# A change to a kernel

A Trainium2 kernel in raw Bass. Each change is traced through the code before it is run; then its result is given, and at the end why.

## The inputs

From the reference program:

~~~python
kernel_name = 'mk_audio_tower_d2_tok_audfeat512_r4_4d01a3'
~~~

The reference program's inputs, by name, type and shape:

~~~text
x: float32 [16, 750, 128]
L0_tok_kernel: float32 [3, 128, 384]
L0_attn_q_w: float32 [128, 128]
L0_attn_kv_w: float32 [256, 128]
L0_ffn_Wg: float32 [128, 8]
L0_ffn_W1: float32 [8, 128, 256]
L0_ffn_b1: float32 [8, 256]
L0_ffn_W2: float32 [8, 256, 128]
L0_ffn_b2: float32 [8, 128]
L1_attn_W_in: float32 [128, 512]
L1_attn_b_in: float32 [512]
L1_attn_Wq: float32 [64, 32]
L1_attn_Wk: float32 [64, 32]
L1_attn_Wv: float32 [64, 64]
L1_attn_W_out: float32 [512, 128]
L1_attn_b_out: float32 [128]
L1_ffn_gate_w: float32 [8, 128]
L1_ffn_gate_b: float32 [8]
L1_ffn_sw1: float32 [2, 512, 128]
L1_ffn_sb1: float32 [2, 512]
L1_ffn_sw2: float32 [2, 128, 512]
L1_ffn_sb2: float32 [2, 128]
L1_ffn_rw1: float32 [8, 512, 128]
L1_ffn_rb1: float32 [8, 512]
L1_ffn_rw2: float32 [8, 128, 512]
L1_ffn_rb2: float32 [8, 128]
~~~

## The kernel

This version passes the check below. Parts that the changes do not touch are left out, as marked.

~~~python
from contextlib import ExitStack
import concourse.bass as bass
from concourse import mybir
F32 = mybir.dt.float32
F32R = mybir.dt.float32r
ALU = mybir.AluOpType
ACT = mybir.ActivationFunctionType
AX = mybir.AxisListType
P = 128
B = 16
T_IN = 750
WINDOW = 3
# ... lines 13 to 28 left out
def at_least(k, low):
    return not isinstance(k, int) or k >= low
# ... lines 31 to 69 left out
def weights_and_statistics(nc, g, jobs, tag, taken):
# ... lines 71 to 78 left out
    with ExitStack() as ctx:
        sem = semaphores(nc, ctx, "_" + tag)
        def sb(name, shape):
            return ctx.enter_context(nc.sbuf_tensor(f"{name}_{tag}", shape, F32))
# ... lines 83 to 94 left out
        with nc.Block() as block:
# ... lines 96 to 103 left out
            def _(pe):
                for j, (hi, lo, view, turned) in enumerate(pieces):
# ... lines 106 to 111 left out
                    for c in range(n):
                        last = pe.transpose(turn[j % RING][0:cols, c, 0:rows], raw[0:rows, j % RING, c, 0:cols],
                                            g.ident[0:rows, 0:rows])
# ... lines 115 to 159 left out
def turn_tiles(pe, g, turn, rows):
    for c, n in enumerate(ROWS):
        last = pe.transpose(turn[:, c // 4, (c % 4) * P:(c % 4) * P + n], rows[0:n, c, :], g.ident[0:n, 0:n])
# ... lines 163 to 169 left out
def constants(nc, ctx, g):
    g.ident = ctx.enter_context(nc.sbuf_tensor("ident", [P, P], F32))
    made = ctx.enter_context(nc.semaphore("ident_zeroed"))
    with nc.Block() as block:
        @block.gpsimd
        def _(pool):
            pool.memset(g.ident[:], 0.0).then_inc(made, 1)
            pool.wait_ge(made, 1)
            pool.affine_select(out=g.ident[:], in_=g.ident[:], compare_op=ALU.not_equal, fill=1.0, base=0,
# ... lines 179 to 182 left out
def quasi_recurrent(nc, g, x, w):
    GATES = 3
    with ExitStack() as ctx:
        def sb(name, shape, dt=F32):
            return ctx.enter_context(nc.sbuf_tensor(name, shape, dt))
# ... lines 188 to 209 left out
        with nc.Block() as block:
# ... lines 211 to 224 left out
            def _(pe):
                def turn(b, slot):
# ... lines 227 to 230 left out
                    for c, n in enumerate(rows_in):
                        last = pe.transpose(turn_in[:, c // 4, (c % 4) * P:(c % 4) * P + n], x_rows[0:n, slot, c, :],
                                            g.ident[0:n, 0:n])
# ... lines 234 to 247 left out
                def turn_back(b, slot):
# ... lines 249 to 251 left out
                    for c, n in enumerate(ROWS):
                        last = pe.transpose(turn_out[0:n, c // 4, (c % 4) * P:(c % 4) * P + P],
                                            hid[:, slot, c * P:c * P + n], g.ident[:, :])
# ... lines 255 to 342 left out
def attention_inputs(nc, g, w, q_parts, k_parts, v_rows):
    SCALE = float(P) ** -0.5
    with ExitStack() as ctx:
        def sb(name, shape, dt=F32):
            return ctx.enter_context(nc.sbuf_tensor(name, shape, dt))
# ... lines 348 to 369 left out
        with nc.Block() as block:
# ... lines 371 to 379 left out
            def _(pe):
                def turn_rows(b, slot):
# ... lines 382 to 384 left out
                    for c, n in enumerate(ROWS):
                        last = pe.transpose(turn[:, c // 4, (c % 4) * P:(c % 4) * P + n], rows[0:n, slot, c, :],
                                            g.ident[0:n, 0:n])
# ... lines 388 to 416 left out
                        act.wait_ge(v_done, b - 1)
                    act.copy(y_hi[:, slot, 0:512], turn[:, 0, :])
                    act.copy(y_hi[:, slot, 512:T], turn[:, 1, 0:T - 512]).then_inc(rounded, 1)
                def keep(b, slot):
                    if at_least(b, 2):
                        act.wait_ge(stored[slot], (b - slot) * (8 * STORES))
                    for j in range(2):
                        act.wait_ge(done[j], b + 1)
                        act.mul(out_hi[j][:, slot, :].rearrange("p (h n) -> p h n", h=2), proj[j][:, :, 0:HALF],
                                SCALE if j == 0 else 1.0).then_inc(hi_done[j], 1)
                    act.wait_ge(v_done, b + 1)
                    if not at_least(b, 1):
                        act.wait_ge(ones_set, 1)
                    for c, n in enumerate(ROWS):
                        last = act.copy(v_out[0:n, slot, :, c, :, 0:DH],
                                        v_proj[0:n, c // 4, (c % 4) * P:(c % 4 + 1) * P]
                                        .rearrange("p (a k d) -> p a k d", a=GROUPS, k=GH))
                    last.then_inc(v_kept, 1)
                def step(b, slot):
                    if before(b, B - 1):
                        round_y(b + 1, 1 - slot)
                    keep(b, slot)
                round_y(0, 0)
                steps(act, B, 2, step)
            @block.vector
            def _(dve):
                def split_y(b, slot):
                    dve.wait_ge(rounded, b + 1)
                    dve.tensor_tensor(y_lo[:, slot, 0:512], turn[:, 0, :], y_hi[:, slot, 0:512].bitcast(F32),
                                      ALU.subtract)
                    dve.tensor_tensor(y_lo[:, slot, 512:T], turn[:, 1, 0:T - 512],
                                      y_hi[:, slot, 512:T].bitcast(F32), ALU.subtract).then_inc(split, 1)
                def low(b, slot):
                    for j in range(2):
                        dve.wait_ge(hi_done[j], b + 1)
                        dve.scalar_tensor_tensor(
                            out=out_lo[j][:, slot, :].rearrange("p (h n) -> p h n", h=2), in0=proj[j][:, :, 0:HALF],
                            scalar=SCALE if j == 0 else 1.0,
                            in1=out_hi[j][:, slot, :].bitcast(F32).rearrange("p (h n) -> p h n", h=2),
                            op0=ALU.mult, op1=ALU.subtract).then_inc(lo_done[j], 1)
                def step(b, slot):
                    if before(b, B - 1):
                        split_y(b + 1, 1 - slot)
                    low(b, slot)
                split_y(0, 0)
                steps(dve, B, 2, step)
            @block.sync
            def _(sp):
                def save(b, slot):
                    asker = (b + B // 2) % B
                    for j, (dram, batch) in enumerate([(q_parts, b), (k_parts, asker)]):
                        sp.wait_ge(lo_done[j], b + 1)
                        for part, src in enumerate([out_hi[j], out_lo[j]]):
                            sp.dma_start(dram[part, bass.ds(batch * P, P), :], src[:, slot, :].bitcast(F32)
                                         ).then_inc(stored[slot], 16)
                    sp.wait_ge(v_kept, b + 1)
                    sp.dma_start(v_rows[bass.ds(asker * GROUPS, GROUPS), :, :].rearrange("g p n -> p g n"),
                                 v_out[:, slot, :, :, :, :].rearrange("p g c k d -> p g (c k d)")
                                 ).then_inc(stored[slot], 16)
                steps(sp, B, 2, save)
                for slot in range(2):
                    sp.wait_ge(stored[slot], 16 * STORES * (B // 2))
def cross_attention(nc, g, w):
    with ExitStack() as ctx:
        q_parts = nc.dram_tensor("q_parts", (2, UNITS * GH * DH, T), F32, kind="Internal").ap()
        k_parts = nc.dram_tensor("k_parts", (2, UNITS * GH * DH, T), F32, kind="Internal").ap()
        v_rows = nc.dram_tensor("v_rows", (UNITS, P, TILES * GH * VCOLS), F32, kind="Internal").ap()
        attention_inputs(nc, g, w, q_parts, k_parts, v_rows)
        def sb(name, shape, dt=F32):
            return ctx.enter_context(nc.sbuf_tensor(name, shape, dt))
        sem = semaphores(nc, ctx)
        SLOTS = 3
        PAIRS = GH // 2
        LOWER = P // 2
        MAX_ROW = 3 * DH
        PAD = TILES * P
        STEPS = 2 * (TILES // 2)
        WIDE_KEYS = 512
        TAIL = T - WIDE_KEYS
        RING = 3
# ... lines 497 to 502 stand in the diff
        probs = sb("probs", [P, 2, 2, GH, HALF])
        part_max = sb("part_max", [P, 2, PAIRS, TILES, 2])
        neg_max = sb("neg_max", [P, GH * TILES])
        max_rows = sb("max_rows", [GH * TILES, P], F32R)
        ones = sb("ones", [1, PAIRS, T])
        o_cols = sb("o_cols", [P, T])
        o_raw = sb("o_raw", [P, TILES, GH, VCOLS])
        o_rows = sb("o_rows", [P, TILES, GH, DH])
        inverse = sb("inverse", [P, TILES, GH, 1])
        score = [ctx.enter_context(nc.psum_tensor(f"score{k}", [P, 2, 512], F32)) for k in range(2)]
        ring = [ctx.enter_context(nc.psum_tensor(f"to_dve{k}", [P, 512], F32)) for k in range(RING)]
        o_sum = ctx.enter_context(nc.psum_tensor("o_sum", [P, 512], F32))
        qk_loaded = [sem(f"qk_loaded{k}") for k in range(SLOTS)]
        v_loaded = [sem(f"v_loaded{k}") for k in range(SLOTS)]
        ones_made, ones_placed, zeroed, padded = sem("ones_made"), sem("ones_placed"), sem("zeroed"), sem("o_padded")
        filled, used = sem("ring_filled"), sem("ring_used")
        negated, row_loaded = sem("negated"), sem("row_loaded")
        tile_filled, tile_used, pv_done = sem("tile_filled"), sem("tile_used"), sem("pv_done")
        o_copied, inverted, divided, added = sem("o_copied"), sem("inverted"), sem("divided"), sem("added")
        QK_LOADS, ROW_LOADS = 12, 2
        def tiles_of(u):
            out = []
            for s in range(STEPS):
                for k in range(GH):
                    out.append(("exp", s, k))
                    if s == 4 and k == 1 and before(u, UNITS - 1):
                        out.append(("max", s, k))
                if s == 2 and at_least(u, 1):
                    out.append(("out", s, GH))
            return out
        PER_UNIT = len(tiles_of(1))
        first_tile = [1]
        for u in range(UNITS):
            first_tile.append(first_tile[-1] + len(tiles_of(u)))
        assert PER_UNIT % 2 == 0 and all(first_tile[u] == u * PER_UNIT for u in range(1, UNITS))
        OUT_LAST = first_tile[UNITS]
        def spot(u, kind, s=0, k=0):
            names = [t if t[0] == "exp" else t[:1] for t in tiles_of(u)]
            at = names.index(("exp", s, k) if kind == "exp" else (kind,))
            if isinstance(u, int):
                return first_tile[u] + at, (first_tile[u] + at) % 2
            return u * PER_UNIT + at, at % 2
        def probe_of(i):
            group, kind = divmod(i, 3)
            j, rest = divmod(group, 2 * (TILES // 2))
            return (j, *divmod(rest, 2), kind)
        def ring_at(u, s, k):
            return u * PROBES + ((STEPS + EARLY) * SHARE + s * SHARE + k)
        def probes_in(u, s):
            ahead, chunk = (1, s + EARLY) if s < STEPS - EARLY else (2, s - (STEPS - EARLY))
            if not before(u, UNITS - ahead):
                return []
            return [(ahead, chunk * SHARE + k, ring_at(u, s, k)) for k in range(SHARE)]
        opening = [(0, i, i) for i in range(PROBES)] + [(1, i, PROBES + i) for i in range(EARLY * SHARE)]
        with nc.Block() as block:
            @block.gpsimd
            def _(pool):
                pool.memset(ones[:, :, :], 1.0).then_inc(ones_made, 1)
                pool.memset(o_raw[96:P, TILES - 1, :, :], 1.0).then_inc(padded, 1)
                for u in range(UNITS):
                    pool.wait_ge(inverted, u + 1)
                    pool.tensor_tensor(o_rows[:, :, :, :], o_raw[:, :, :, 0:DH],
                                       inverse[:, :, :, :].broadcast_to([P, TILES, GH, DH]), ALU.mult
                                       ).then_inc(divided, 1)
                    pool.wait_ge(divided, u + 1)
                    for c0, n, rows in [(0, TILES - 1, P), (TILES - 1, 1, LAST)]:
                        at = (u // GROUPS) * TILES + c0
                        h = g.h[0:rows, at:at + n, :].rearrange("p c (d k) -> p c k d", k=HEADS)[
                            :, :, (u % GROUPS) * GH:(u % GROUPS + 1) * GH, :]
                        last = pool.tensor_tensor(h, h, o_rows[0:rows, c0:c0 + n, :, :], ALU.add)
                    last.then_inc(added, 1)
            @block.sync
            def _(sp):
                def load_qk(u, slot):
                    if at_least(u, SLOTS):
                        sp.wait_ge(tile_filled, u * PER_UNIT - (SLOTS - 1) * PER_UNIT)
                    for stack, dram, parts in [(q_stack, q_parts, (0, 0, 1)), (k_stack, k_parts, (0, 1, 0))]:
                        for r, part in enumerate(parts):
                            heads = dram[part, bass.ds(u * (GH * DH), GH * DH), :].rearrange(
                                "(j k d) n -> k d j n", j=PAIRS, k=2)
                            for k in range(2):
                                at = k * LOWER + r * DH
                                sp.dma_start(stack[slot][at:at + DH, :, 0:T].bitcast(F32), heads[k, :, :, :]
                                             ).then_inc(qk_loaded[slot], 16)
                def load_v(u, slot):
                    if at_least(u, SLOTS):
                        sp.wait_ge(pv_done, u * STEPS - (SLOTS - 1) * STEPS)
                    sp.dma_start(v_sb[slot][:, :, :, :].rearrange("p c k d -> p (c k d)"),
                                 v_rows[bass.ds(u, 1), :, :].rearrange("o p n -> (o p) n")).then_inc(v_loaded[slot], 16)
                def place_row(slot, ready):
                    sp.wait_ge(tile_used, ready)
                    for k in range(2):
                        at = k * LOWER + MAX_ROW
                        sp.dma_start(q_stack[slot][at:at + 1, :, :].bitcast(F32).rearrange("o j (c p) -> o (j c) p", p=P),
                                     max_rows[k * PAIRS * TILES:(k + 1) * PAIRS * TILES, :].bitcast(F32)
                                     ).then_inc(row_loaded, 16)
                def step(u, slot):
                    if before(u, UNITS - 2):
                        load_qk(u + 2, (slot + 2) % SLOTS)
                        load_v(u + 2, (slot + 2) % SLOTS)
                    if before(u, UNITS - 1):
                        place_row((slot + 1) % SLOTS, spot(u, "max")[0] + 1)
                for k in range(2):
                    load_qk(k, k)
                    load_v(k, k)
                sp.wait_ge(ones_made, 1)
                for slot in range(SLOTS):
                    for k in range(2):
                        at = k * LOWER + MAX_ROW
                        sp.dma_start(k_stack[slot][at:at + 1, :, :].bitcast(F32), ones[:, :, :]
                                     ).then_inc(ones_placed, 16)
                place_row(0, 1)
                steps3(sp, UNITS, 2, 3, step)
            @block.tensor
            def _(pe):
                def await_qk(u, slot):
                    if isinstance(u, int):
                        pe.wait_ge(qk_loaded[slot], 16 * QK_LOADS * (u // SLOTS + 1))
                    else:
                        pe.wait_ge(qk_loaded[slot], (u // SLOTS) * (16 * QK_LOADS) + 16 * QK_LOADS)
                def probe(u, slot, item):
                    ahead, i, at = item
                    its_slot = (slot + ahead) % SLOTS
                    j, pair, k, kind = probe_of(i)
                    if i == 0:
                        await_qk(u + ahead, its_slot)
                    if at_least(at, RING):
                        pe.wait_ge(used, at - (RING - 1))
                    rows = slice(k * LOWER, k * LOWER + MAX_ROW)
                    for c, keys, at_col in ([(2 * pair, slice(WIDE_KEYS, T), 0), (2 * pair + 1, slice(WIDE_KEYS, T), TAIL)]
                                            if kind == 2 else [(2 * pair + kind, slice(0, WIDE_KEYS), 0)]):
                        last = pe.matmul(ring[i % RING][0:ROWS[c], at_col:at_col + keys.stop - keys.start],
                                         q_stack[its_slot][rows, j, c * P:c * P + ROWS[c]],
                                         k_stack[its_slot][rows, j, keys], start=True, stop=True)
                    last.then_inc(filled, 1)
                def claim(at):
                    if at_least(at, 2):
                        pe.wait_ge(tile_used, at - 1)
                def score_two(u, slot, s, item):
                    at, tile = spot(u, "exp", s, item)
                    m, j = divmod(item, PAIRS)
                    half, pair = divmod(s, TILES // 2)
                    c = 2 * pair + m
                    claim(at)
                    for k in range(2):
                        rows = slice(k * LOWER, k * LOWER + MAX_ROW + 1)
                        last = pe.matmul(score[tile][0:ROWS[c], k, 0:HALF], k_stack[slot][rows, j, c * P:c * P + ROWS[c]],
                                         q_stack[slot][rows, j, HALVES[half]], start=True, stop=True)
                    last.then_inc(tile_filled, 1)
                def turn_max(unit, at, tile):
                    pe.wait_ge(negated, unit + 1)
                    claim(at)
                    pe.transpose(score[tile][0:GH * TILES, 0, 0:P], neg_max[:, :], g.ident[:, :]).then_inc(tile_filled, 1)
                def turn_out(unit, at, tile):
                    pe.wait_ge(o_copied, unit * 2 + 2)
                    claim(at)
                    for c, n in enumerate(ROWS):
# ... lines 660 to 665 stand in the diff
                    if s == 0 and m == 0:
                        pe.wait_ge(v_loaded[slot], 16 * (u // SLOTS + 1) if isinstance(u, int) else
                                   (u // SLOTS) * 16 + 16)
                    pe.wait_ge(tile_used, spot(u, "exp", s, (m + 1) * PAIRS - 1)[0] + 1)
                    if m == 0 and pair == 0 and (at_least(u, 1) or half):
                        pe.wait_ge(o_copied, u * 2 + half)
                    for head in range(GH):
                        last = pe.matmul(o_sum[head * LANE:head * LANE + VCOLS, 0:HALF],
                                         v_sb[slot][0:ROWS[c], c, head, :], probs[0:ROWS[c], s % 2, m, head, :],
                                         start=(c == 0), stop=(c == TILES - 1))
                    if m == 1:
                        last.then_inc(pv_done, 1)
                def step(u, slot):
                    pe.wait_ge(row_loaded, u * (16 * ROW_LOADS) + 16 * ROW_LOADS)
                    if not at_least(u, 1):
                        pe.wait_ge(ones_placed, 16 * 2 * SLOTS)
                    for s in range(STEPS):
                        todo = probes_in(u, s)
                        def some(n):
                            for item in todo[:n]:
                                probe(u, slot, item)
                            del todo[:n]
                        def sums(m):
                            if s:
# ... lines 690 to 695 stand in the diff
                        some(1)
                        sums(0)
                        if s == 4 and before(u, UNITS - 1):
                            turn_max(u + 1, *spot(u, "max"))
                        score_two(u, slot, s, 2)
                        some(2)
                        score_two(u, slot, s, 3)
                        some(1)
# ... lines 704 to 715 stand in the diff
                turn_out(UNITS - 1, OUT_LAST, OUT_LAST % 2)
            @block.vector
            def _(dve):
                def take(u, item):
                    ahead, i, at = item
                    unit = u + ahead
                    j, pair, k, kind = probe_of(i)
                    if i == 0 and at_least(unit, 1):
                        dve.wait_ge(negated, unit)
                    dve.wait_ge(filled, at + 1)
                    if kind == 2:
                        dve.tensor_reduce(part_max[:, k, j, 2 * pair:2 * pair + 2, 1],
                                          ring[i % RING][:, 0:2 * TAIL].rearrange("p (c n) -> p c n", c=2),
                                          AX.X, ALU.max).then_inc(used, 1)
                    else:
                        c = 2 * pair + kind
                        dve.tensor_reduce(part_max[0:ROWS[c], k, j, c, 0:1], ring[i % RING][0:ROWS[c], :],
                                          AX.X, ALU.max).then_inc(used, 1)
                    if i == PROBES - 1:
                        dve.wait_ge(used, at + 1)
                        dve.tensor_reduce(neg_max[:, :], part_max[:, :, :, :, :].rearrange("p k j c h -> p (k j c) h"),
                                          AX.X, ALU.max, negate=True).then_inc(negated, 1)
                def invert(at):
                    dve.wait_ge(tile_used, at + 1)
                    dve.reciprocal(inverse[:, :, :, :], o_raw[:, :, :, DH:VCOLS]).then_inc(inverted, 1)
                def step(u, slot):
                    for s in range(STEPS):
                        if s == 4 and at_least(u, 1):
                            invert(spot(u, "out")[0])
                        for item in probes_in(u, s):
                            take(u, item)
                dve.memset(part_max[:, :, :, :, :], 0.0).then_inc(zeroed, 1)
                dve.memset(o_sum[:, :], 0.0).then_inc(zeroed, 1)
                dve.wait_ge(zeroed, 2)
                for item in opening:
                    take(0, item)
                steps3(dve, UNITS, 2, 3, step)
                invert(OUT_LAST)
            @block.scalar
            def _(act):
                def copy_o(u, half):
                    act.wait_ge(pv_done, u * STEPS + (half + 1) * (STEPS // 2))
                    act.copy(o_cols[:, HALVES[half]], o_sum[:, 0:HALF]).then_inc(o_copied, 1)
                def keep_out(unit, at, tile):
                    act.wait_ge(tile_filled, at + 1)
                    if at_least(unit, 1):
                        act.wait_ge(added, unit)
                    else:
                        act.wait_ge(padded, 1)
                    o = score[tile][:, :, :].rearrange("p b (c k e) -> p (b c) k e", k=GH, e=LANE)
                    act.copy(o_raw[:, 0:TILES - 1, :, :], o[:, 0:TILES - 1, :, 0:VCOLS])
                    act.copy(o_raw[0:LAST, TILES - 1:TILES, :, :], o[0:LAST, TILES - 1:TILES, :, 0:VCOLS]
                             ).then_inc(tile_used, 1)
                def keep_max(unit, at, tile):
                    act.wait_ge(tile_filled, at + 1)
                    if at_least(unit, 1):
                        act.wait_ge(row_loaded, unit * (16 * ROW_LOADS))
                    act.copy(max_rows[:, :], score[tile][0:GH * TILES, 0, 0:P]).then_inc(tile_used, 1)
                def step(u, slot):
                    for kind, s, k in tiles_of(u):
                        if kind == "max":
                            keep_max(u + 1, *spot(u, "max"))
                            continue
                        if kind == "out":
                            keep_out(u - 1, *spot(u, "out"))
                            continue
                        at, tile = spot(u, "exp", s, k)
                        m, j = divmod(k, PAIRS)
                        n = ROWS[2 * (s % (TILES // 2)) + m]
                        act.wait_ge(tile_filled, at + 1)
                        if at_least(u, 1) or s >= 2:
                            act.wait_ge(pv_done, u * STEPS + (s - 1))
                        act.activation(probs[0:n, s % 2, m, 2 * j:2 * j + 2, :], score[tile][0:n, :, 0:HALF], ACT.Exp
                                       ).then_inc(tile_used, 1)
                        if k == 0 and s == 1 and at_least(u, 1):
                            copy_o(u - 1, 1)
                        if k == 0 and s == 4:
                            copy_o(u, 0)
                keep_max(0, 0, 0)
                steps3(act, UNITS, 2, 3, step)
# ... lines 796 to 800 left out
def router_logits(nc, g, wg_hi, wg_lo, bias, logits, tag, keep=None):
    with ExitStack() as ctx:
        def sb(name, shape, dt=F32):
            return ctx.enter_context(nc.sbuf_tensor(f"{name}_{tag}", shape, dt))
        def ps(name, shape):
            return ctx.enter_context(nc.psum_tensor(f"{name}_{tag}", shape, F32))
        sem = semaphores(nc, ctx, "_" + tag)
# ... lines 808 to 821 left out
        with nc.Block() as block:
# ... lines 823 to 839 left out
            def _(pe):
# ... lines 841 to 860 left out
                for c, n in enumerate(ROWS):
                    last = pe.transpose(back[0:n, c // 4, c % 4, :], kept[:, c * P:c * P + n], g.ident[:, :])
# ... lines 863 to 911 left out
def route(nc, g, logits, gates, k_tokens, k_experts, tag, later):
    N = B * TILES
    with ExitStack() as ctx:
        def sb(name, shape, dt=F32):
            return ctx.enter_context(nc.sbuf_tensor(f"{name}_{tag}", shape, dt))
# ... lines 917 to 926 left out
        sem = semaphores(nc, ctx, "_" + tag)
# ... lines 928 to 1005 left out
def gated_ffn(nc, g, w1_hi, w1_lo, b1, w2_hi, w2_lo, b2, shared_b2, blocks, shared, gates, out, tag):
# ... lines 1007 to 1025 left out
    with ExitStack() as ctx:
        def sb(name, shape, dt=F32):
            return ctx.enter_context(nc.sbuf_tensor(f"{name}_{tag}", shape, dt))
        def ps(name, shape):
            return ctx.enter_context(nc.psum_tensor(f"{name}_{tag}", shape, F32))
        sem = semaphores(nc, ctx, "_" + tag)
# ... lines 1032 to 1052 left out
        with nc.Block() as block:
# ... lines 1054 to 1101 left out
            def _(pe):
                def turn_rows(b, slot, part):
# ... lines 1104 to 1107 left out
                    for c in range(3 * part, 3 * part + 3):
                        last = pe.transpose(turn[:, (c % 3) * P:(c % 3) * P + ROWS[c]], rows[0:ROWS[c], c, :],
                                            g.ident[0:ROWS[c], 0:ROWS[c]])
# ... lines 1111 to 1129 left out
                def turn_back(b, slot, part):
# ... lines 1131 to 1134 left out
                    for c in range(3 * part, 3 * part + 3):
                        last = pe.transpose(back[0:ROWS[c], c % 3, :], acc[:, slot, c * P:c * P + ROWS[c]],
                                            g.ident[:, :])
# ... lines 1138 to 1241 left out
        sem = semaphores(nc, ctx, "_" + tag)
# ... lines 1243 to 1255 left out
def expert_choice(nc, g, w, records, d, e):
# ... lines 1257 to 1259 left out
    with ExitStack() as ctx:
        def sb(name, shape, dt=F32):
            return ctx.enter_context(nc.sbuf_tensor(name, shape, dt))
# ... lines 1263 to 1297 left out
def slice_storage(nc, ctx):
    d = Shared()
    def sb(name, shape, dt=F32):
        return ctx.enter_context(nc.sbuf_tensor(name, shape, dt))
# ... lines 1302 to 1307 left out
def mixture_storage(nc, ctx):
    e = Shared()
    def sb(name, shape, dt=F32):
        return ctx.enter_context(nc.sbuf_tensor(name, shape, dt))
# ... lines 1312 to 1319 left out
def later_weights(nc, ctx, g, w, records, d, e):
# ... lines 1321 to 1328 left out
    def sb(name, shape, dt=F32):
        return ctx.enter_context(nc.sbuf_tensor(f"l_{name}", shape, dt))
# ... lines 1331 to 1344 left out
    bank = [ctx.enter_context(nc.psum_tensor(f"l_bank{j}", [P, UNIT * P], F32)) for j in range(RING)]
# ... lines 1346 to 1366 left out
    def small_bank(name, rows):
        at, n = SMALL_AT[name]
        return bank[SMALL_JOB % RING][0:rows, at:at + n]
    def heads4(j):
        return bank[j % RING][:, :].rearrange("p (h o) -> p h o", o=P)
# ... lines 1372 to 1411 left out
    def turn_piece(pe, n):
# ... lines 1413 to 1415 left out
        for k in range(UNIT):
            last = pe.transpose(bank[j % RING][:, k * P:(k + 1) * P], raw[:, n % RING, k, :], g.ident[:, :])
# ... lines 1418 to 1421 left out
    def tensor(pe):
# ... lines 1423 to 1426 left out
        for name, src, rows, cols in [("wv", wv_raw, S_DIM, S_DIM), ("b_in", b_in_raw, S_HEADS, S_DIM),
# ... lines 1428 to 1430 left out
            last = pe.transpose(small_bank(name, cols), src[:, :], g.ident[0:rows, 0:rows])
        last.then_inc(turned, 1)
        for k in range(2):
            claim(pe, WIN_JOB + k)
            for h in range(4):
                last = pe.transpose(heads4(WIN_JOB + k)[0:S_DIM, h, :], win_raw[:, 4 * k + h, :], g.ident[:, :])
# ... lines 1437 to 1448 left out
        qk = bank[QK_JOB % RING][:, :].rearrange("p (h j s) -> p h j s", j=2, s=SLICES)
# ... lines 1450 to 1462 left out
        bias = bank[BIAS_JOB % RING]
# ... lines 1464 to 1470 left out
        for h in range(S_HEADS):
            at = slice((h % 4) * SLICES, (h % 4 + 1) * SLICES)
            last = pe.matmul(bank[BK_JOB % RING][at, h // 4:h // 4 + 1], wqk[:, 1, :], b_col[:, h:h + 1],
# ... lines 1474 to 1477 left out
    def scalar(act):
# ... lines 1479 to 1511 left out
        qk = bank[QK_JOB % RING][:, :].rearrange("p (h j s) -> p h j s", j=2, s=SLICES)
# ... lines 1513 to 1522 left out
        act.copy(d.bias_q[:, 0, :], bank[BIAS_JOB % RING][:, 0:HS])
        act.copy(bq_whole[:, :], bank[BIAS_JOB % RING][:, 0:HS])
        act.copy(bo_whole[:, :, :], bank[BIAS_JOB % RING][:, HS:HS + 2 * P].rearrange("p (j o) -> p j o", j=2)
                 ).then_inc(evacuated, 1)
        act.wait_ge(turned, BK_JOB + 1)
        act.copy(d.bias_k[:, :], bank[BK_JOB % RING][:, 0:2]).then_inc(evacuated, 1)
# ... lines 1529 to 1557 left out
def slice_attention(nc, g, d, slots):
    with ExitStack() as ctx:
        def sb(name, shape, dt=F32):
            return ctx.enter_context(nc.sbuf_tensor(name, shape, dt))
# ... lines 1562 to 1615 left out
        with nc.Block() as block:
# ... lines 1617 to 1653 left out
            def _(pe):
# ... lines 1655 to 1678 left out
                def k_turn(b, part):
# ... lines 1680 to 1683 left out
                    for c in range(c0, c0 + n_tiles):
                        at = c - c0
                        for j in range(2):
                            last = pe.transpose((PB, PC)[part][0:ROWS[c], at // 2, (at % 2) * HS + j * P:
                                                               (at % 2) * HS + (j + 1) * P],
                                                k_exp[:, j, c * P:c * P + ROWS[c]], g.ident[:, :])
# ... lines 1690 to 1707 left out
                def q_turn(b, slot, j):
# ... lines 1709 to 1711 left out
                    for c, n in enumerate(ROWS):
                        src = q_sb[0:n, slot, c * S_HEADS + j * 4:c * S_HEADS + (j + 1) * 4, :]
                        last = pe.transpose((PB, PC)[j][:, c // 4, (c % 4) * P:(c % 4) * P + n],
                                            src.rearrange("p h s -> p (h s)"), g.ident[0:n, 0:n])
# ... lines 1716 to 1894 left out
UNIT = HID_E // P
SHARED = 2
REC = 4 * HID_E + 8
def dispatch(nc, g, logits, rows, places, second, table):
# ... lines 1899 to 1901 left out
    with ExitStack() as ctx:
        def sb(name, shape, dt=F32):
            return ctx.enter_context(nc.sbuf_tensor(f"p_{name}", shape, dt))
        def ps(name, shape):
            return ctx.enter_context(nc.psum_tensor(f"p_{name}", shape, F32))
# ... lines 1907 to 2024 left out
def experts(nc, g, records, slots, sums, rows, places, second, table, w1_hi, w1_lo, w2_hi, w2_lo, b1, b2, out):
# ... lines 2026 to 2041 left out
    with ExitStack() as ctx:
        def sb(name, shape, dt=F32):
            return ctx.enter_context(nc.sbuf_tensor(f"m_{name}", shape, dt))
        def ps(name, shape):
            return ctx.enter_context(nc.psum_tensor(f"m_{name}", shape, F32))
# ... lines 2047 to 2088 left out
        with nc.Block() as block:
# ... lines 2090 to 2167 left out
            def _(pe):
                def turn_rows(m):
# ... lines 2170 to 2174 left out
                    for q in range(SUB):
                        src = rows[:, i * SUB + q, 0:P] if kind == "shared" else row_in[:, i % ROWS_IN, q, 0:P]
                        last = pe.transpose(turn[:, q, :], src, g.ident[:, :])
# ... lines 2178 to 2200 left out
                def turn_back(m):
# ... lines 2202 to 2204 left out
                    for q in range(SUB):
                        last = pe.transpose(back[:, q, :], made[:, m % 2, q * P:(q + 1) * P], g.ident[:, :])
# ... lines 2207 to 2293 left out
def mixture(nc, g, e, records, slots, out):
    N = B * TILES
    with ExitStack() as ctx:
        def sb(name, shape, dt=F32):
            return ctx.enter_context(nc.sbuf_tensor(name, shape, dt))
# ... lines 2299 to 2348 left out
~~~

## The check

Each version is built for the chip and then run in the instruction-level simulator with its race detector on. The run must end, and the outputs must be finite and agree with the reference within bounds. A version can fail by a data race, a semaphore race, a deadlock, NaN or inf, wrong values, a read of memory that it has not written, or a refusal by the build. The simulator fills memory that was never written with NaN and refuses most reads of bytes that still belong to an earlier tile. The race detector takes semaphore waits and drains, with what follows from them, as order. Queue order serves between TensorE's matmuls and transposes, except in the row-tile case below; on another engine it does not order a compute instruction's write after an earlier compute instruction's read, whatever the distance. It also counts as data races, when nothing orders them, two engines on one PSUM bank and 32-partition quadrant, reads included; two matmuls from different row tiles of one tiling mode into one bank and quadrant; and two Pool instructions in which different Q7 cores both read or both write the same 16 partitions, the cores being counted from each operand's start partition. A wait on an engine's compute instruction covers its earlier compute instructions. Most reads of SBUF or PSUM bytes last written under another tensor's name are refused, padding included.

## Change 1, to the kernel above

~~~diff
--- before.py
+++ after.py
@@ -497,6 +497,7 @@
         SHARE = 6
         PROBES = SHARE * STEPS
         EARLY = 2
+        SPARE = 512 - P
         q_stack = [sb(f"q_stack{k}", [P, PAIRS, PAD], F32R) for k in range(SLOTS)]
         k_stack = [sb(f"k_stack{k}", [P, PAIRS, T], F32R) for k in range(SLOTS)]
         v_sb = [sb(f"v_sb{k}", [P, TILES, GH, VCOLS]) for k in range(SLOTS)]
@@ -660,6 +661,9 @@
                         last = pe.transpose(score[tile][0:n, c // 4, (c % 4) * P:(c % 4 + 1) * P],
                                             o_cols[:, c * P:c * P + n], g.ident[:, :])
                     last.then_inc(tile_filled, 1)
+                def stream(n):
+                    for _ in range(n):
+                        pe.matmul(score[0][:, 0, SPARE:SPARE + P], g.ident[:, :], g.ident[:, :], start=True, stop=True)
                 def sum_one(u, slot, s, m):
                     half, pair = divmod(s, TILES // 2)
                     c = 2 * pair + m
@@ -690,6 +694,8 @@
                                 sum_one(u, slot, s - 1, m)
                             elif at_least(u, 1):
                                 sum_one(u - 1, (slot + 2) % SLOTS, STEPS - 1, m)
+                            else:
+                                stream(4)
                         score_two(u, slot, s, 0)
                         some(2)
                         score_two(u, slot, s, 1)
@@ -704,12 +710,15 @@
                         sums(1)
                         if s == 2 and at_least(u, 1):
                             turn_out(u - 1, *spot(u, "out"))
+                            if not at_least(u, 2):
+                                stream(12)
                 pe.wait_ge(zeroed, 2)
                 for item in opening[:PROBES]:
                     probe(0, 0, item)
                 turn_max(0, 0, 0)
                 for item in opening[PROBES:]:
                     probe(0, 0, item)
+                stream(20)
                 steps3(pe, UNITS, 2, 3, step)
                 for m in range(2):
                     sum_one(UNITS - 1, (UNITS - 1) % SLOTS, STEPS - 1, m)
~~~

### Trace

1. The hunks, in order.
   - Hunk 1: `SPARE = 512 - P` = 384, a column index.
   - Hunk 2: `stream(n)` issues n matmuls of `g.ident` by `g.ident` into `score[0][:, 0, 384:512]`: the first bank of `score[0]`, all 128 partitions, with no wait and no increment.
   - Hunk 3: `stream(4)` in `sums(m)` when s = 0 and u = 0, so twice.
   - Hunk 4: `stream(12)` after `turn_out` when s = 2 and u = 1; `stream(20)` between the opening probes and `steps3`.

2. Operand legality. `g.ident` is an F32 [128, 128] SBUF tensor, filled by `constants` under that name. The output is 128 fp32 columns of one PSUM bank: 384 + 128 = 512, so it ends exactly at the bank's edge. TensorE writing PSUM is legal. The array is used whole, while `score_two` and `probe` use halves starting at partitions 0 and 64; those are not two row tiles of one tiling mode. SBUF and PSUM do not grow. Nothing here calls for a refusal.

3. Accumulation flags. Does `start=True` in `stream` break an open group? The Trainium skill's PSUM page says such a matmul clears the written bits of its whole bank over the quadrants it writes. In `score[0]`, every printed matmul is `start=True, stop=True` and the rest are transposes, so no sum is carried there. The accumulating group lives in `o_sum`, another bank. Closed.

4. `stream(20)`. Before it, `turn_max(0, 0, 0)` writes `score[0][0:GH * TILES, 0, 0:P]` and increments `tile_filled` to 1. ScalarE's `keep_max(0, 0, 0)` waits for `tile_filled` ≥ 1, then runs `act.copy(max_rows[:, :], score[tile][0:GH * TILES, 0, 0:P]).then_inc(tile_used, 1)`, a read of the same bank from partition 0.
   Does anything hold `stream(20)` behind that read? Between them stand `opening[PROBES:]`, with at = 36 to 47, since PROBES = 6 · STEPS and STEPS = 6 (`tiles_of` tests s = 4, and TILES is 6 by the 3-tile parts). They wait on `used` up to 45, incremented by VectorE reductions. Those reductions wait on `filled`, `negated`, `used` and `zeroed`, none raised by ScalarE. `await_qk(1, 1)` waits on loads that the sync queue issues before `place_row(0, 1)`. On the sync queue only `place_row` waits on `tile_used`, and PE meets its `row_loaded` in `step`, after `stream(20)`. Columns 0–127 and 384–511 do not overlap, yet the bank and quadrant 0 are the same. TensorE write and ScalarE read are unordered: a bank conflict.

5. `stream(4)` at u = 0, s = 0. On entry, `row_loaded` ≥ 32 puts `keep_max` before it, so that earlier read is now safe. Then `score_two` item 0 takes at = 1, tile 1; item 1 takes at = 2, tile 0. It writes both banks of `score[0]` and raises `tile_filled` to 3. ScalarE's wait for at + 1 = 3 then releases `act.activation(... score[tile][0:n, :, 0:HALF] ...)`, which reads the first bank. PE continues with `some(1)` and `sums(0)`, whose new `else` arm runs `stream(4)` at once. The probe waits concern `used` only. The first PE wait covering this read is the later `claim(4)`, for `tile_used` ≥ 3, in item 3. Again an unordered pair. `sums(1)` repeats this: item 3 (at = 4, tile 0) raises `tile_filled` to 5, and the next four matmuls run beside the exp of tile 4.

6. `stream(12)` at u = 1, s = 2. `tiles_of(1)` has 24 exps, one max and one out, so PER_UNIT = 26; the out comes after 12 exps, at 26 + 12 = 38, tile 0. `turn_out` writes `score[0]`, with c = 3 in first-bank columns 384:512. ScalarE's `keep_out` waits for `tile_filled` ≥ 39 and copies tiles 0 to 4, c = 3 included. `stream(12)` follows with no claim on `tile_used`. Here even the bytes coincide: TensorE may overwrite tile 3's attention output with an identity matrix before it is read. Wrong values are possible, besides the race. Units 2 and later skip it through `at_least(u, 2)`.

7. Could the spare columns excuse steps 4 and 5? No: the check counts two engines on one bank and 32-partition quadrant as a race, whichever columns they touch, and the PSUM page has the guard go by bank and quadrant rather than by address.

8. Weighing. The faults are met in order: `stream(20)` against `keep_max`, `stream(4)` against the exps, then `stream(12)` against `keep_out`. The missing order holds on every schedule. The wrong values of step 6 depend on timing and come later. No added wait can deadlock, and no counter changes. The forecast is a data race on the first bank of `score[0]`.

Verdict before the run: it fails with a data race (chance of passing: 3 in 100).

### Result

The version failed with a data race.

~~~text
PsumBankConflict: PSUM bank conflict (core 0): PE WRITE(score0) and the earlier Activation READ(score0) both use PSUM bank 0, partitions 0-31, and nothing orders them: the earlier instruction is Activation instruction #293 and engine PE is only synchronized with Activation instructions through #292.
Prior Instruction I-5593 : ACT TensorCopy wait:S[tile_filled]>=1 out=[dt.float32r@max_rows_set:[[128, 24], [1, 128]]] in=[dt.float32@score0_set:[[1024, 24], [1, 128]]]  update:S[tile_used]++1
Current Instruction I-2464 :  PE Matmult out=[dt.float32@score0_set+384:[[1024, 128], [1, 128]]] in=[dt.float32@ident_set:[[128, 128], [1, 128]], dt.float32@ident_set:[[128, 128], [1, 128]]] start_tensor_calc=True stop_tensor_calc=True tile_size=(128, 128) tile_position=(0, 0) 
~~~

## Trying a fix

Step 4 found this pair: the PE write `score0_set+384` is `stream(20)`, and the Activation read is the copy in `keep_max(0, 0, 0)`. Steps 5 and 6 name the same slip in the other calls. Each burst needs the tile that PE fills next, behind that tile's own `claim`.

~~~diff
--- before.py
+++ after.py
@@ -662,7 +662,8 @@
                                             o_cols[:, c * P:c * P + n], g.ident[:, :])
                     last.then_inc(tile_filled, 1)
-                def stream(n):
+                def stream(n, at):
+                    claim(at)
                     for _ in range(n):
-                        pe.matmul(score[0][:, 0, SPARE:SPARE + P], g.ident[:, :], g.ident[:, :], start=True, stop=True)
+                        pe.matmul(score[at % 2][:, 0, SPARE:SPARE + P], g.ident[:, :], g.ident[:, :], start=True, stop=True)
                 def sum_one(u, slot, s, m):
                     half, pair = divmod(s, TILES // 2)
@@ -696,5 +697,5 @@
                                 sum_one(u - 1, (slot + 2) % SLOTS, STEPS - 1, m)
                             else:
-                                stream(4)
+                                stream(4, spot(u, "exp", s + m, 2 - 2 * m)[0])
                         score_two(u, slot, s, 0)
                         some(2)
@@ -712,5 +713,5 @@
                             turn_out(u - 1, *spot(u, "out"))
                             if not at_least(u, 2):
-                                stream(12)
+                                stream(12, spot(u, "exp", s + 1, 0)[0])
                 pe.wait_ge(zeroed, 2)
                 for item in opening[:PROBES]:
@@ -719,5 +720,5 @@
                 for item in opening[PROBES:]:
                     probe(0, 0, item)
-                stream(20)
+                stream(20, 1)
                 steps3(pe, UNITS, 2, 3, step)
                 for m in range(2):
~~~

The bursts take at = 1, 3, 5 and 39, all tile 1. The first has no earlier reader in this block; the others wait for `tile_used` of 2, 4 and 38, which cover the reads of tiles 1, 3 and 37. The next ScalarE read of `score[1]` waits for a later PE increment. The same claims already follow in the code, so a deadlock is unlikely, and no count or space changes. The remaining risk is a left-out line, such as in `steps3`. Chance of passing: 93 in 100.

The patched version passed the check.

The run confirms that the patched version has no reported race; it was not run on a chip. The patch cures the fault. "Each burst needs the tile that PE fills next" is too strong: `score[0]` would also serve behind waits for `tile_used` of 1, 3, 5 and 39. It gives up the later bursts' freedom to run while PE would wait in the following `claim`. No hunk was tested alone.

## Why change 1 failed

The rule that decides the case, in the check and on the PSUM page, is per bank and 32-partition quadrant: disjoint columns do not separate two engines. Before the change, `claim(at)` stood ahead of each `score` write that reuses a tile, so PE wrote only after ScalarE's read of the tile two places earlier.

On a chip the PSUM page gives `PSUM_COLLISION`, status 1004 and mostly wrong read data whenever the accesses overlap. The probes in between may let this copy finish first; whether this pair overlaps is not run. The `stream(4)` writes follow the exps' release much more closely.

The trace in hindsight. Step 4 decided it. STEPS = 6 rested on TILES = 6, inferred since its definition is left out; the message's 24 partitions agree if GH is 4. Step 6 also leaned on the unseen `steps3` peeling unit 1. The failing run settles only step 4's pair. Steps 5 and 6 were not reported; the patched version has neither hazard, as all the bursts moved to `score[1]` behind `claim(at)`.

To carry over. When filler matmuls are added to a PSUM tile, list every access by another engine, read or write, to that bank and quadrant, and find what orders each one before the fillers or after them; unused columns of the same bank give no protection.
